# A change to a kernel

A Trainium2 kernel in Tile for eight cores. Each change is traced through the code before it is run; then its result is given, and at the end why.

## The inputs

From the reference program:

~~~python
kernel_name = 'mk_seq_postln_d1_jaxref_r4_5de41b'
~~~

The reference program's inputs, by name, type and shape, before any split over the cores:

~~~text
L0_attn_embedded: bfloat16 [8, 512, 256]
L0_attn_Wq: bfloat16 [256, 256]
L0_attn_bq: bfloat16 [256]
L0_attn_Wk: bfloat16 [256, 256]
L0_attn_bk: bfloat16 [256]
L0_attn_Wv: bfloat16 [256, 256]
L0_attn_bv: bfloat16 [256]
L0_attn_gamma: bfloat16 [256]
L0_attn_beta: bfloat16 [256]
L0_ffn_w1_w: bfloat16 [1024, 256]
L0_ffn_w1_s: bfloat16 [1024]
L0_ffn_w2_w: bfloat16 [1024, 256]
L0_ffn_w2_s: bfloat16 [1024]
L0_ffn_h1_w: bfloat16 [1024, 1024]
L0_ffn_h1_s: bfloat16 [1024]
L0_ffn_h2_w: bfloat16 [1024, 1024]
L0_ffn_h2_s: bfloat16 [1024]
L0_ffn_w3_w: bfloat16 [256, 1024]
L0_ffn_w3_s: bfloat16 [256]
~~~

## The kernel

This version passes the check below.

~~~python
import concourse.bass as bass
from concourse import mybir
from concourse.masks import make_identity
BF = mybir.dt.bfloat16
F32 = mybir.dt.float32
ACT = mybir.ActivationFunctionType
ALU = mybir.AluOpType
AX = mybir.AxisListType
def input_shard_spec():
    return {"L0_attn_embedded": (("core_a", "core_b", "hbm"), None, None)}
def kernel(tc, ins, outs):
    nc = tc.nc
    out = outs[0]
    x_d = ins["L0_attn_embedded"][0]
    SC = 1.0 / float(512.0 ** 0.5)
    EPS = 1e-5
    from contextlib import ExitStack
    with ExitStack() as es:
        cp = es.enter_context(tc.sbuf_pool(name="consts", bufs=1))
        wp = es.enter_context(tc.sbuf_pool(name="weights", bufs=1))
        ap_ = es.enter_context(tc.sbuf_pool(name="acts", bufs=1))
        pp = es.enter_context(tc.sbuf_pool(name="probs", bufs=3))
        tp = es.enter_context(tc.sbuf_pool(name="tmp", bufs=2))
        ps_s = es.enter_context(tc.psum_pool(name="ps_s", bufs=3))
        ps_t = es.enter_context(tc.psum_pool(name="ps_t", bufs=3))
        ps_a = es.enter_context(tc.psum_pool(name="ps_a", bufs=1))
        ps_m = es.enter_context(tc.psum_pool(name="ps_m", bufs=1))
        ET = mybir.EngineType
        es.enter_context(tc.manual_schedule(engines={ET.PE, ET.Activation, ET.DVE, ET.Pool, ET.SP}))
        wqP = wp.tile([128, 2, 16, 32], BF, name="wqP")
        wkP = wp.tile([128, 2, 16, 32], BF, name="wkP")
        wvP = wp.tile([128, 2, 16, 32], BF, name="wvP")
        nc.gpsimd.memset(wqP[:], 0.0)
        nc.vector.memset(wkP[:], 0.0)
        nc.gpsimd.memset(wvP[:], 0.0)
        def wload(name, d, rows, cols):
            t = wp.tile([128, cols // 128, rows], BF, name=name)
            nc.sync.dma_start_transpose(out=t[:], in_=d)
            return t
        xT = wload("xT", x_d, 512, 256)
        wqT = wload("wqT", ins["L0_attn_Wq"][:, :], 256, 256)
        wkT = wload("wkT", ins["L0_attn_Wk"][:, :], 256, 256)
        wvT = wload("wvT", ins["L0_attn_Wv"][:, :], 256, 256)
        w1T = wload("w1T", ins["L0_ffn_w1_w"][:, :], 1024, 256)
        w2T = wload("w2T", ins["L0_ffn_w2_w"][:, :], 1024, 256)
        h1T = wload("h1T", ins["L0_ffn_h1_w"][:, :], 1024, 1024)
        h2T = wload("h2T", ins["L0_ffn_h2_w"][:, :], 1024, 1024)
        w3T = wload("w3T", ins["L0_ffn_w3_w"][:, :], 256, 1024)
        brow = cp.tile([1, 2, 16, 32], BF, name="brow")
        nc.vector.memset(brow[:], 0.0)
        nc.vector.memset(brow[:, 1, :, 16:17], 1.0)
        nc.scalar.dma_start(out=brow[:, 0, :, 0:16], in_=ins["L0_attn_bq"][:].rearrange("(o h d) -> o h d", o=1, d=16))
        nc.scalar.dma_start(out=brow[:, 1, :, 0:16], in_=ins["L0_attn_bk"][:].rearrange("(o h d) -> o h d", o=1, d=16))
        bvb = cp.tile([128, 16, 32], BF, name="bvb")
        nc.gpsimd.memset(bvb[:], 0.0)
        nc.gpsimd.memset(bvb[:, :, 16:17], 1.0)
        nc.scalar.dma_start(
            out=bvb[:, :, 0:16],
            in_=ins["L0_attn_bv"][:].rearrange("(h d) -> h d", d=16).partition_broadcast(128))
        x_sb = ap_.tile([128, 4, 256], BF, name="x_sb")
        nc.gpsimd.dma_start(out=x_sb[:], in_=x_d.rearrange("(t p) c -> p t c", p=128))
        scr = cp.tile([32, 128], BF, name="scr")
        for i, n in enumerate(["w1_s", "w2_s", "h1_s", "h2_s"]):
            nc.gpsimd.dma_start(out=scr[8 * i:8 * i + 8, :], in_=ins["L0_ffn_" + n][:].rearrange("(a b) -> a b", b=128))
        gam = cp.tile([128, 256], BF, name="gam")
        bet = cp.tile([128, 256], BF, name="bet")
        w3s = cp.tile([128, 256], BF, name="w3s")
        nc.gpsimd.dma_start(out=gam[:], in_=ins["L0_attn_gamma"][:].partition_broadcast(128))
        nc.gpsimd.dma_start(out=bet[:], in_=ins["L0_attn_beta"][:].partition_broadcast(128))
        nc.gpsimd.dma_start(out=w3s[:], in_=ins["L0_ffn_w3_s"][:].partition_broadcast(128))
        ident = cp.tile([128, 128], BF, name="ident")
        make_identity(nc, ident[:])
        one1 = cp.tile([1, 1], BF, name="one1")
        nc.vector.memset(one1[:], 1.0)
        mps = [cp.tile([128, 4, 32], BF, name="mpad%d" % i) for i in range(3)]
        for m_ in mps:
            nc.vector.memset(m_[:], 0.0)
        vone = cp.tile([128, 32], BF, name="vone")
        nc.vector.memset(vone[:], 0.0)
        nc.vector.memset(vone[:, 16:17], 1.0)
        mhalf = cp.tile([128, 1], F32, name="mhalf")
        nc.vector.memset(mhalf[:], -0.5)
        def padw(P_, T_, eng):
            o, i = P_[:, :, :, 0:16], T_[:].rearrange("p a (h d) -> p a h d", d=16)
            if eng is nc.scalar:
                eng.copy(o, i)
            else:
                eng.tensor_copy(o, i)
        bps = ps_m.tile([128, 8], F32, name="mm")
        for j in range(2):
            for g in range(4):
                nc.tensor.matmul(bps[:, 4 * j + g:4 * j + g + 1],
                                 brow[:, j, 4 * g:4 * g + 4, :].rearrange("p h d -> p (h d)"), one1[:],
                                 start=True, stop=True)
        bcol = cp.tile([128, 8], F32, name="bcol")
        nc.vector.tensor_copy(bcol[:], bps[:])
        scol = cp.tile([128, 32], F32, name="scol")
        def mk_scol():
            sps = ps_m.tile([128, 32], BF, name="mm")
            nc.tensor.transpose(sps[:], scr[:], ident[0:32, 0:32])
            nc.scalar.copy(scol[:], sps[:])
        qT = ap_.tile([128, 4, 512], BF, name="qT")
        kT = ap_.tile([128, 4, 512], BF, name="kT")
        qA = ap_.tile([128, 4, 512], BF, name="qA")
        vF = ap_.tile([128, 4, 16, 32], BF, name="vF")
        vZ = ap_.tile([128, 4, 16, 32], BF, name="vZ")
        nc.gpsimd.memset(vZ[:], 0.0)
        def proj_qk(dst, wP, j, g, pool, nm, eng):
            p = pool.tile([128, 512], F32, name=nm)
            for a in range(2):
                nc.tensor.matmul(p[:], wP[:, a, 4 * g:4 * g + 4, :].rearrange("p h d -> p (h d)"), xT[:, a, :],
                                 start=(a == 0), stop=(a == 1))
            bias = bcol[:, 4 * j + g:4 * j + g + 1]
            if eng is nc.scalar:
                nc.scalar.activation(dst[:, g, :], p[:], ACT.Identity, bias=bias)
            else:
                nc.vector.tensor_scalar(out=dst[:, g, :], in0=p[:], scalar1=bias, scalar2=None, op0=ALU.add)
        def proj_v(kt):
            p = ps_t.tile([128, 512], F32, name="st")
            for a in range(2):
                nc.tensor.matmul(p[:], xT[:, a, kt * 128:(kt + 1) * 128],
                                 wvP[:, a].rearrange("p h d -> p (h d)"), start=(a == 0), stop=(a == 1))
            nc.vector.tensor_add(vF[:, kt].rearrange("p h d -> p (h d)"), p[:], bvb[:].rearrange("p h d -> p (h d)"))
            nc.gpsimd.tensor_copy(vZ[:, kt, :, 0:16], vF[:, kt, :, 0:16])
        def s_head(u, hh):
            g, qt = divmod(u, 4)
            r = slice(32 * hh, 32 * hh + 32)
            s = ps_s.tile([128, 512], F32, name="s")
            nc.tensor.matmul(s[:], qT[r, g, qt * 128:(qt + 1) * 128], kT[r, g, :], start=True, stop=True)
            nc.vector.tensor_reduce(out=mps[u % 3][:, hh, 16:17], in_=s[:], axis=AX.X, op=ALU.max, negate=True)
        def q_part(u):
            g, qt = divmod(u, 4)
            c = slice(qt * 128, qt * 128 + 128)
            p = ps_m.tile([128, 128], F32, name="mm")
            nc.tensor.matmul(p[:], mps[u % 3][:].rearrange("p h d -> p (h d)"), ident[:], start=True, stop=False)
            nc.tensor.matmul(p[:], ident[:], qT[:, g, c], start=False, stop=True)
            nc.scalar.copy(qA[:, g, c], p[:])
        avs = [None] * 4
        Ps = {}
        def t_head(u, hh):
            g, qt = divmod(u, 4)
            c = slice(qt * 128, qt * 128 + 128)
            if hh == 0:
                Ps[u] = pp.tile([128, 4, 4, 128], BF, name="P")
            r = slice(32 * hh, 32 * hh + 32)
            st = ps_t.tile([128, 4, 128], F32, name="st")
            for kt in range(4):
                nc.tensor.matmul(st[:, kt, :], kT[r, g, kt * 128:(kt + 1) * 128], qA[r, g, c], start=True, stop=True)
            nc.scalar.activation(Ps[u][:, hh], st[:], ACT.Exp, scale=SC)
        Pms = {}
        def mask(u):
            g, qt = divmod(u, 4)
            Pms[u] = pp.tile([128, 4, 128], BF, name="Pm")
            nc.gpsimd.affine_select(out=Pms[u][:], in_=Ps[u][:, :, qt, :], pattern=[[0, 4], [-1, 128]],
                                    compare_op=ALU.is_ge, fill=0.0, base=0, channel_multiplier=1)
        def av_part(u):
            g, qt = divmod(u, 4)
            if qt == 0:
                avs[g] = ps_a.tile([128, 512], F32, name="av")
            av = avs[g]
            c = slice(qt * 128, qt * 128 + 128)
            P, Pm = Ps.pop(u), Pms.pop(u)
            mms = [(kt, "F" if kt > qt else "1", False) for kt in range(4)] + [(qt, "Z", True)]
            for n, (kt, w, masked) in enumerate(mms):
                for hh in range(4):
                    r = slice(32 * hh, 32 * hh + 32)
                    W = vone[:] if w == "1" else (vF if w == "F" else vZ)[:, kt, 4 * g + hh, :]
                    nc.tensor.matmul(av[r, c], W, Pm[:, hh, :] if masked else P[:, hh, kt, :],
                                     start=(n == 0), stop=(n == 4), skip_group_check=True)
        x1 = ap_.tile([128, 4, 256], BF, name="x1")
        x1T = ap_.tile([128, 2, 512], BF, name="x1T")
        xb = ap_.tile([128, 4, 256], F32, name="xb")
        def stats(src):
            st6 = tp.tile([128, 6], F32, name="st6")
            mv = tp.tile([128, 2], F32, name="mv")
            rs = tp.tile([128, 1], F32, name="rs")
            nc.vector.bn_stats(st6[:], src)
            nc.vector.bn_aggr(mv[:], st6[:])
            nc.vector.tensor_scalar(out=rs[:], in0=mv[:, 1:2], scalar1=EPS, scalar2=None, op0=ALU.add)
            nc.gpsimd.tensor_tensor(out=rs[:], in0=rs[:], in1=mhalf[:], op=ALU.pow)
            return mv, rs
        def z_steps(g):
            T = {}
            def e(f):
                return f
            def tr():
                T["zt"] = tp.tile([128, 16, 32], F32, name="zt")
                nc.vector.transpose(out=T["zt"][:], in_=avs[g][:].rearrange("p (t j) -> p j t", j=16))
            def rec():
                T["rd"] = tp.tile([128, 16, 1], F32, name="rd")
                nc.vector.reciprocal(T["rd"][:], T["zt"][:, :, 16:17])
            def mul():
                T["y"] = tp.tile([128, 16, 16], F32, name="y")
                nc.vector.tensor_mul(T["y"][:], T["zt"][:, :, 0:16], T["rd"][:].to_broadcast([128, 16, 16]))
                T["yf"] = T["y"][:].rearrange("p j d -> p (j d)")
            def add():
                (nc.vector if g == 3 else nc.gpsimd).tensor_tensor(out=T["yf"], in0=T["yf"], in1=x_sb[:, g, :], op=ALU.add)
            def mkstats(key):
                def bn():
                    T["st6"] = tp.tile([128, 6], F32, name="st6")
                    nc.vector.bn_stats(T["st6"][:], T[key])
                def agg():
                    T["mv"] = tp.tile([128, 2], F32, name="mv")
                    nc.vector.bn_aggr(T["mv"][:], T["st6"][:])
                def rs():
                    T["rs"] = tp.tile([128, 1], F32, name="rs")
                    nc.vector.tensor_scalar(out=T["rs"][:], in0=T["mv"][:, 1:2], scalar1=EPS, scalar2=None, op0=ALU.add)
                    nc.gpsimd.tensor_tensor(out=T["rs"][:], in0=T["rs"][:], in1=mhalf[:], op=ALU.pow)
                return [bn, agg, rs]
            def n1():
                T["yn"] = tp.tile([128, 256], F32, name="yn")
                T["ynf"] = T["yn"][:]
                nc.vector.scalar_tensor_tensor(out=T["ynf"], in0=T["yf"], scalar=T["mv"][:, 0:1], in1=gam[:],
                                               op0=ALU.subtract, op1=ALU.mult)
            def n2():
                nc.vector.scalar_tensor_tensor(out=T["ynf"], in0=T["ynf"], scalar=T["rs"][:], in1=xb[:, g, :],
                                               op0=ALU.mult, op1=ALU.add)
            def n3():
                nc.vector.tensor_scalar(out=x1[:, g, :], in0=T["ynf"], scalar1=T["mv"][:, 0:1], scalar2=T["rs"][:],
                                        op0=ALU.subtract, op1=ALU.mult)
            def pt():
                T["p"] = ps_m.tile([128, 2, 128], BF, name="mm")
                for a in range(2):
                    nc.tensor.transpose(T["p"][:, a, :], x1[:, g, a * 128:(a + 1) * 128], ident[:])
            def cp_():
                nc.scalar.copy(x1T[:, :, g * 128:(g + 1) * 128], T["p"][:])
            nop = lambda: None
            if g == 3:
                return [tr, rec, mul, add] + mkstats("yf") + [n1, n2] + mkstats("ynf") + [n3, pt, cp_]
            return [tr, rec, mul, add, nop] + mkstats("yf") + [n1, n2] + mkstats("ynf") + [nop, n3, nop, pt, cp_]
        hA = ap_.tile([128, 8, 512], BF, name="hA")
        hB = ap_.tile([128, 8, 512], BF, name="hB")
        mine = ap_.tile([128, 4, 256], BF, name="mine")
        def l1(f, ot):
            tk = slice(f * 256, f * 256 + 256)
            oc = slice(ot * 128, ot * 128 + 128)
            ab = ps_s.tile([128, 2, 256], F32, name="s")
            for w, W in enumerate((w1T, w2T)):
                for a in range(2):
                    nc.tensor.matmul(ab[:, w, :], W[:, a, oc], x1T[:, a, tk], start=(a == 0), stop=(a == 1))
            si = tp.tile([128, 256], F32, name="si")
            nc.scalar.activation(si[:], ab[:, 0, :], ACT.Silu, scale=scol[:, ot:ot + 1])
            nc.vector.scalar_tensor_tensor(out=hA[:, ot, tk], in0=ab[:, 1, :], scalar=scol[:, 8 + ot:9 + ot], in1=si[:],
                                           op0=ALU.mult, op1=ALU.mult)
        def hid(f, src, W, dst, so, o2):
            tk = slice(f * 256, f * 256 + 256)
            p = ps_t.tile([128, 2, 256], F32, name="st")
            for i in range(2):
                ot = 2 * o2 + i
                for k in range(8):
                    nc.tensor.matmul(p[:, i, :], W[:, k, ot * 128:ot * 128 + 128], src[:, k, tk], start=(k == 0), stop=(k == 7))
            for i in range(2):
                ot = 2 * o2 + i
                nc.scalar.activation(dst[:, ot, tk], p[:, i, :], ACT.Gelu, scale=scol[:, so + ot:so + ot + 1])
        def w3(g):
            o = ps_s.tile([128, 256], F32, name="s")
            for k in range(8):
                nc.tensor.matmul(o[:], hA[:, k, g * 128:g * 128 + 128], w3T[:, k, :], start=(k == 0), stop=(k == 7))
            y = tp.tile([128, 256], F32, name="yo")
            nc.vector.tensor_mul(y[:], o[:], w3s[:])
            nc.vector.tensor_add(y[:], y[:], x1[:, g, :])
            mv, rs = stats(y[:])
            nc.vector.tensor_scalar(out=mine[:, g, :], in0=y[:], scalar1=mv[:, 0:1], scalar2=rs[:],
                                    op0=ALU.subtract, op1=ALU.mult)
        padw(wqP, wqT, nc.vector)
        padw(wkP, wkT, nc.scalar)
        proj_qk(qT, wqP, 0, 0, ps_s, "s", nc.scalar)
        proj_qk(kT, wkP, 1, 0, ps_t, "st", nc.vector)
        padw(wvP, wvT, nc.gpsimd)
        for hh in range(4):
            s_head(0, hh)
        proj_qk(qT, wqP, 0, 1, ps_t, "st", nc.scalar)
        for hh in range(4):
            s_head(1, hh)
            if hh == 0:
                q_part(0)
            if hh == 1:
                proj_qk(kT, wkP, 1, 1, ps_t, "st", nc.scalar)
        for kt in range(4):
            proj_v(kt)
        mk_scol()
        later = [[] for _ in range(64 + 32)]
        for i, g in enumerate((2, 3)):
            later[4 + 4 * i].append(lambda g=g: proj_qk(qT, wqP, 0, g, ps_t, "st", nc.scalar))
            later[6 + 4 * i].append(lambda g=g: proj_qk(kT, wkP, 1, g, ps_t, "st", nc.scalar))
        for g in range(4):
            later[12 * g].append(lambda g=g: nc.gpsimd.tensor_tensor(
                out=xb[:, g, :], in0=x_sb[:, g, :], in1=bet[:], op=ALU.add))
        for g in range(4):
            base = 4 * (4 * g + 4) + 3
            for i, f in enumerate(z_steps(g)):
                later[base + i].append(f)
        for u in range(17):
            for h in range(4):
                if u + 2 < 16:
                    s_head(u + 2, (h + 2) % 4)
                if u < 16:
                    t_head(u, h)
                if h == 2 and u > 0:
                    av_part(u - 1)
                if h == 1 and u + 1 < 16:
                    q_part(u + 1)
                if h == 3 and u < 16:
                    mask(u)
                for f in later[4 * u + h]:
                    f()
        fl = [f for l in later[68:] for f in l]
        def nxt():
            if fl:
                fl.pop(0)()
        every = ap_.tile([128, 8, 4, 256], BF, name="every")
        for f in range(2):
            for ot in range(8):
                l1(f, ot)
                nxt()
            for o2 in range(4):
                hid(f, hA, h1T, hB, 16, o2)
                for _ in range(4):
                    nxt()
            for o2 in range(4):
                hid(f, hB, h2T, hA, 24, o2)
            for t in range(2):
                w3(2 * f + t)
            with tc.collective(replica_groups=[list(range(8))], shared_outs=[every[:, :, 2 * f:2 * f + 2, :]], sems=1) as cc:
                (recv,) = cc.sems
                dst = every[:, :, 2 * f:2 * f + 2, :]
                cc.remote_dma_broadcast_einops(dst.rearrange("p r t c -> p r (t c)"),
                                               mine[:, 2 * f:2 * f + 2, :].rearrange("p t c -> p (t c)"),
                                               remote_sem=recv, repeat="R p f -> S p R f")
                cc.wait_inc(recv, 16, acquire=[dst])
            for r in range(8):
                nc.sync.dma_start(out=out[r][256 * f:256 * f + 256, :].rearrange("(t p) c -> p t c", p=128), in_=every[:, r, 2 * f:2 * f + 2, :])
~~~

## The check

Each version is built for the chip and then run in the instruction-level simulator with its race detector on. The run must end, and the outputs must be finite and agree with the reference within bounds. A version can fail by a data race, a semaphore race, a deadlock, NaN or inf, wrong values, a read of memory that it has not written, or a refusal by the build. The simulator fills memory that was never written with NaN and refuses most reads of bytes that still belong to an earlier tile. Tile gives a tile its slot at its first write; tiles of one tag take their slots in the order in which the code first writes them, while other ready work may be reordered; a deadlock over slots is found when the kernel is built. The race detector takes semaphore waits and drains, with what follows from them, as order. Queue order serves between TensorE's matmuls and transposes, except in the row-tile case below; on another engine it does not order a compute instruction's write after an earlier compute instruction's read, whatever the distance. It also counts as data races, when nothing orders them, two engines on one PSUM bank and 32-partition quadrant, reads included; two matmuls from different row tiles of one tiling mode into one bank and quadrant; and two Pool instructions in which different Q7 cores both read or both write the same 16 partitions, the cores being counted from each operand's start partition. A wait on an engine's compute instruction covers its earlier compute instructions. Most reads of SBUF or PSUM bytes last written under another tensor's name are refused, padding included.

## Change 1, to the kernel above

~~~diff
--- before.py
+++ after.py
@@ -22,7 +22,8 @@
         pp = es.enter_context(tc.sbuf_pool(name="probs", bufs=3))
         tp = es.enter_context(tc.sbuf_pool(name="tmp", bufs=2))
         ps_s = es.enter_context(tc.psum_pool(name="ps_s", bufs=3))
-        ps_t = es.enter_context(tc.psum_pool(name="ps_t", bufs=3))
+        ps_t = es.enter_context(tc.psum_pool(name="ps_t", bufs=2))
+        ps_f = es.enter_context(tc.psum_pool(name="ps_f", bufs=1))
         ps_a = es.enter_context(tc.psum_pool(name="ps_a", bufs=1))
         ps_m = es.enter_context(tc.psum_pool(name="ps_m", bufs=1))
         ET = mybir.EngineType
@@ -51,12 +52,12 @@
         nc.vector.memset(brow[:, 1, :, 16:17], 1.0)
         nc.scalar.dma_start(out=brow[:, 0, :, 0:16], in_=ins["L0_attn_bq"][:].rearrange("(o h d) -> o h d", o=1, d=16))
         nc.scalar.dma_start(out=brow[:, 1, :, 0:16], in_=ins["L0_attn_bk"][:].rearrange("(o h d) -> o h d", o=1, d=16))
-        bvb = cp.tile([128, 16, 32], BF, name="bvb")
-        nc.gpsimd.memset(bvb[:], 0.0)
-        nc.gpsimd.memset(bvb[:, :, 16:17], 1.0)
-        nc.scalar.dma_start(
-            out=bvb[:, :, 0:16],
-            in_=ins["L0_attn_bv"][:].rearrange("(h d) -> h d", d=16).partition_broadcast(128))
+        bvr = cp.tile([1, 16, 32], BF, name="bvr")
+        nc.vector.memset(bvr[:], 0.0)
+        nc.vector.memset(bvr[:, :, 16:17], 1.0)
+        nc.scalar.dma_start(out=bvr[:, :, 0:16], in_=ins["L0_attn_bv"][:].rearrange("(o h d) -> o h d", o=1, d=16))
+        or1 = cp.tile([1, 128], BF, name="or1")
+        nc.vector.memset(or1[:], 1.0)
         x_sb = ap_.tile([128, 4, 256], BF, name="x_sb")
         nc.gpsimd.dma_start(out=x_sb[:], in_=x_d.rearrange("(t p) c -> p t c", p=128))
         scr = cp.tile([32, 128], BF, name="scr")
@@ -95,10 +96,14 @@
         bcol = cp.tile([128, 8], F32, name="bcol")
         nc.vector.tensor_copy(bcol[:], bps[:])
         scol = cp.tile([128, 32], F32, name="scol")
+        s1h = cp.tile([128, 8], F32, name="s1h")
+        s12 = cp.tile([128, 8], F32, name="s12")
         def mk_scol():
             sps = ps_m.tile([128, 32], BF, name="mm")
             nc.tensor.transpose(sps[:], scr[:], ident[0:32, 0:32])
-            nc.scalar.copy(scol[:], sps[:])
+            nc.vector.tensor_copy(scol[:], sps[:])
+            nc.vector.tensor_scalar(out=s1h[:], in0=scol[:, 0:8], scalar1=0.5, scalar2=None, op0=ALU.mult)
+            nc.vector.tensor_mul(s12[:], s1h[:], scol[:, 8:16])
         qT = ap_.tile([128, 4, 512], BF, name="qT")
         kT = ap_.tile([128, 4, 512], BF, name="kT")
         qA = ap_.tile([128, 4, 512], BF, name="qA")
@@ -119,8 +124,9 @@
             p = ps_t.tile([128, 512], F32, name="st")
             for a in range(2):
                 nc.tensor.matmul(p[:], xT[:, a, kt * 128:(kt + 1) * 128],
-                                 wvP[:, a].rearrange("p h d -> p (h d)"), start=(a == 0), stop=(a == 1))
-            nc.vector.tensor_add(vF[:, kt].rearrange("p h d -> p (h d)"), p[:], bvb[:].rearrange("p h d -> p (h d)"))
+                                 wvP[:, a].rearrange("p h d -> p (h d)"), start=(a == 0), stop=False)
+            nc.tensor.matmul(p[:], or1[:], bvr[:].rearrange("p h d -> p (h d)"), start=False, stop=True)
+            nc.scalar.copy(vF[:, kt].rearrange("p h d -> p (h d)"), p[:])
             nc.gpsimd.tensor_copy(vZ[:, kt, :, 0:16], vF[:, kt, :, 0:16])
         def s_head(u, hh):
             g, qt = divmod(u, 4)
@@ -180,22 +186,22 @@
             nc.gpsimd.tensor_tensor(out=rs[:], in0=rs[:], in1=mhalf[:], op=ALU.pow)
             return mv, rs
         def z_steps(g):
+            fast = g in (1, 3)
             T = {}
-            def e(f):
-                return f
             def tr():
                 T["zt"] = tp.tile([128, 16, 32], F32, name="zt")
                 nc.vector.transpose(out=T["zt"][:], in_=avs[g][:].rearrange("p (t j) -> p j t", j=16))
             def rec():
                 T["rd"] = tp.tile([128, 16, 1], F32, name="rd")
                 nc.vector.reciprocal(T["rd"][:], T["zt"][:, :, 16:17])
+            eng = nc.vector if fast else nc.gpsimd
             def mul():
                 T["y"] = tp.tile([128, 16, 16], F32, name="y")
-                nc.vector.tensor_mul(T["y"][:], T["zt"][:, :, 0:16], T["rd"][:].to_broadcast([128, 16, 16]))
+                eng.tensor_tensor(out=T["y"][:], in0=T["zt"][:, :, 0:16], in1=T["rd"][:].to_broadcast([128, 16, 16]), op=ALU.mult)
                 T["yf"] = T["y"][:].rearrange("p j d -> p (j d)")
             def add():
-                (nc.vector if g == 3 else nc.gpsimd).tensor_tensor(out=T["yf"], in0=T["yf"], in1=x_sb[:, g, :], op=ALU.add)
-            def mkstats(key):
+                eng.tensor_tensor(out=T["yf"], in0=T["yf"], in1=x_sb[:, g, :], op=ALU.add)
+            def mkstats(key, nm):
                 def bn():
                     T["st6"] = tp.tile([128, 6], F32, name="st6")
                     nc.vector.bn_stats(T["st6"][:], T[key])
@@ -206,42 +212,68 @@
                     T["rs"] = tp.tile([128, 1], F32, name="rs")
                     nc.vector.tensor_scalar(out=T["rs"][:], in0=T["mv"][:, 1:2], scalar1=EPS, scalar2=None, op0=ALU.add)
                     nc.gpsimd.tensor_tensor(out=T["rs"][:], in0=T["rs"][:], in1=mhalf[:], op=ALU.pow)
-                return [bn, agg, rs]
-            def n1():
+                def nmr():
+                    T["nm"] = tp.tile([128, 1], F32, name="nm")
+                    nc.vector.scalar_tensor_tensor(out=T["nm"][:], in0=T["mv"][:, 0:1], scalar=-1.0, in1=T["rs"][:],
+                                                   op0=ALU.mult, op1=ALU.mult)
+                return [bn, agg, rs] + ([nmr] if nm else [])
+            def yn():
                 T["yn"] = tp.tile([128, 256], F32, name="yn")
                 T["ynf"] = T["yn"][:]
+            def n1f():
+                yn()
                 nc.vector.scalar_tensor_tensor(out=T["ynf"], in0=T["yf"], scalar=T["mv"][:, 0:1], in1=gam[:],
                                                op0=ALU.subtract, op1=ALU.mult)
-            def n2():
+            def n2f():
                 nc.vector.scalar_tensor_tensor(out=T["ynf"], in0=T["ynf"], scalar=T["rs"][:], in1=xb[:, g, :],
                                                op0=ALU.mult, op1=ALU.add)
-            def n3():
+            def n3f():
                 nc.vector.tensor_scalar(out=x1[:, g, :], in0=T["ynf"], scalar1=T["mv"][:, 0:1], scalar2=T["rs"][:],
                                         op0=ALU.subtract, op1=ALU.mult)
+            def n1s():
+                yn()
+                nc.scalar.activation(T["ynf"], T["yf"], ACT.Identity, bias=T["nm"][:], scale=T["rs"][:])
+            def n2s():
+                nc.gpsimd.tensor_tensor(out=T["ynf"], in0=T["ynf"], in1=gam[:], op=ALU.mult)
+                nc.gpsimd.tensor_tensor(out=T["ynf"], in0=T["ynf"], in1=xb[:, g, :], op=ALU.add)
+            def n3s():
+                nc.scalar.activation(x1[:, g, :], T["ynf"], ACT.Identity, bias=T["nm"][:], scale=T["rs"][:])
             def pt():
                 T["p"] = ps_m.tile([128, 2, 128], BF, name="mm")
                 for a in range(2):
                     nc.tensor.transpose(T["p"][:, a, :], x1[:, g, a * 128:(a + 1) * 128], ident[:])
             def cp_():
                 nc.scalar.copy(x1T[:, :, g * 128:(g + 1) * 128], T["p"][:])
-            nop = lambda: None
-            if g == 3:
-                return [tr, rec, mul, add] + mkstats("yf") + [n1, n2] + mkstats("ynf") + [n3, pt, cp_]
-            return [tr, rec, mul, add, nop] + mkstats("yf") + [n1, n2] + mkstats("ynf") + [nop, n3, nop, pt, cp_]
+            def nop():
+                pass
+            if fast:
+                return [tr, rec, mul, add] + mkstats("yf", False) + [n1f, n2f] + mkstats("ynf", False) + [n3f, pt, cp_]
+            return ([tr, rec, mul, add, nop, nop] + mkstats("yf", True) + [nop, n1s, n2s, nop, nop]
+                    + mkstats("ynf", True) + [nop, n3s, nop, pt, cp_])
         hA = ap_.tile([128, 8, 512], BF, name="hA")
         hB = ap_.tile([128, 8, 512], BF, name="hB")
         mine = ap_.tile([128, 4, 256], BF, name="mine")
-        def l1(f, ot):
+        def l1(f, ot, pool, nm):
             tk = slice(f * 256, f * 256 + 256)
             oc = slice(ot * 128, ot * 128 + 128)
-            ab = ps_s.tile([128, 2, 256], F32, name="s")
-            for w, W in enumerate((w1T, w2T)):
-                for a in range(2):
-                    nc.tensor.matmul(ab[:, w, :], W[:, a, oc], x1T[:, a, tk], start=(a == 0), stop=(a == 1))
-            si = tp.tile([128, 256], F32, name="si")
-            nc.scalar.activation(si[:], ab[:, 0, :], ACT.Silu, scale=scol[:, ot:ot + 1])
-            nc.vector.scalar_tensor_tensor(out=hA[:, ot, tk], in0=ab[:, 1, :], scalar=scol[:, 8 + ot:9 + ot], in1=si[:],
-                                           op0=ALU.mult, op1=ALU.mult)
+            T = {}
+            def mm():
+                T["ab"] = pool.tile([128, 2, 256], F32, name=nm)
+                for w, W in enumerate((w1T, w2T)):
+                    for a in range(2):
+                        nc.tensor.matmul(T["ab"][:, w, :], W[:, a, oc], x1T[:, a, tk], start=(a == 0), stop=(a == 1))
+            def act():
+                T["t"] = tp.tile([128, 256], F32, name="si", bufs=3)
+                nc.scalar.activation(T["t"][:], T["ab"][:, 0, :], ACT.Tanh, scale=s1h[:, ot:ot + 1])
+                T["b"] = tp.tile([128, 256], BF, name="sb", bufs=3)
+                nc.scalar.activation(T["b"][:], T["ab"][:, 1, :], ACT.Copy, scale=s12[:, ot:ot + 1])
+            def dve():
+                T["u"] = tp.tile([128, 256], BF, name="su", bufs=3)
+                nc.vector.scalar_tensor_tensor(out=T["u"][:], in0=T["t"][:], scalar=1.0, in1=T["ab"][:, 0, :],
+                                               op0=ALU.add, op1=ALU.mult)
+            def pool_():
+                nc.gpsimd.tensor_tensor(out=hA[:, ot, tk], in0=T["u"][:], in1=T["b"][:], op=ALU.mult)
+            return [mm, act, dve, pool_]
         def hid(f, src, W, dst, so, o2):
             tk = slice(f * 256, f * 256 + 256)
             p = ps_t.tile([128, 2, 256], F32, name="st")
@@ -252,16 +284,39 @@
             for i in range(2):
                 ot = 2 * o2 + i
                 nc.scalar.activation(dst[:, ot, tk], p[:, i, :], ACT.Gelu, scale=scol[:, so + ot:so + ot + 1])
-        def w3(g):
-            o = ps_s.tile([128, 256], F32, name="s")
-            for k in range(8):
-                nc.tensor.matmul(o[:], hA[:, k, g * 128:g * 128 + 128], w3T[:, k, :], start=(k == 0), stop=(k == 7))
-            y = tp.tile([128, 256], F32, name="yo")
-            nc.vector.tensor_mul(y[:], o[:], w3s[:])
-            nc.vector.tensor_add(y[:], y[:], x1[:, g, :])
-            mv, rs = stats(y[:])
-            nc.vector.tensor_scalar(out=mine[:, g, :], in0=y[:], scalar1=mv[:, 0:1], scalar2=rs[:],
-                                    op0=ALU.subtract, op1=ALU.mult)
+        w3S = wp.tile([128, 8, 256], BF, name="w3S")
+        def w3_mm(o, g, ks):
+            if ks[0] == 0:
+                nc.tensor.matmul(o[:], ident[:], x1[:, g, :], start=True, stop=False)
+            for k in ks:
+                nc.tensor.matmul(o[:], hA[:, k, g * 128:g * 128 + 128], w3S[:, k, :], start=False, stop=(k == 7))
+        def w3_fin(os_, gs):
+            st6 = [tp.tile([128, 6], F32, name="st6") for _ in gs]
+            mv = [tp.tile([128, 2], F32, name="mv") for _ in gs]
+            rs = [tp.tile([128, 1], F32, name="rs") for _ in gs]
+            R = range(len(gs))
+            for i in R:
+                nc.vector.bn_stats(st6[i][:], os_[i][:])
+            for i in R:
+                nc.vector.bn_aggr(mv[i][:], st6[i][:])
+            for i in R:
+                nc.vector.tensor_scalar(out=rs[i][:], in0=mv[i][:, 1:2], scalar1=EPS, scalar2=None, op0=ALU.add)
+            for i in R:
+                nc.gpsimd.tensor_tensor(out=rs[i][:], in0=rs[i][:], in1=mhalf[:], op=ALU.pow)
+            for i in R:
+                nc.vector.tensor_scalar(out=mine[:, gs[i], :], in0=os_[i][:], scalar1=mv[i][:, 0:1], scalar2=rs[i][:],
+                                        op0=ALU.subtract, op1=ALU.mult)
+        every = ap_.tile([128, 8, 4, 256], BF, name="every")
+        def send(g0, n):
+            dst = every[:, :, g0:g0 + n, :]
+            with tc.collective(replica_groups=[list(range(8))], shared_outs=[dst], sems=1) as cc:
+                (recv,) = cc.sems
+                cc.remote_dma_broadcast_einops(dst.rearrange("p r t c -> p r (t c)"),
+                                               mine[:, g0:g0 + n, :].rearrange("p t c -> p (t c)"),
+                                               remote_sem=recv, repeat="R p f -> S p R f")
+                cc.wait_inc(recv, 16, acquire=[dst])
+            for g in range(g0, g0 + n):
+                nc.sync.dma_start(out=out[:, 128 * g:128 * g + 128, :].rearrange("r p c -> p r c"), in_=every[:, :, g, :])
         padw(wqP, wqT, nc.vector)
         padw(wkP, wkT, nc.scalar)
         proj_qk(qT, wqP, 0, 0, ps_s, "s", nc.scalar)
@@ -286,10 +341,20 @@
         for g in range(4):
             later[12 * g].append(lambda g=g: nc.gpsimd.tensor_tensor(
                 out=xb[:, g, :], in0=x_sb[:, g, :], in1=bet[:], op=ALU.add))
+        for k2 in range(4):
+            later[16 + 6 * k2].append(lambda k2=k2: nc.gpsimd.tensor_tensor(
+                out=w3S[:, 2 * k2:2 * k2 + 2, :], in0=w3T[:, 2 * k2:2 * k2 + 2, :],
+                in1=w3s[:].rearrange("p (o c) -> p o c", o=1).to_broadcast([128, 2, 256]), op=ALU.mult))
+        zend = 0
         for g in range(4):
             base = 4 * (4 * g + 4) + 3
             for i, f in enumerate(z_steps(g)):
                 later[base + i].append(f)
+            if g == 1:
+                zend = base + i
+        for ot in range(8):
+            for i, f in enumerate(l1(0, ot, ps_f, "f")):
+                later[zend + 2 + 3 * ot + i].append(f)
         for u in range(17):
             for h in range(4):
                 if u + 2 < 16:
@@ -304,29 +369,36 @@
                     mask(u)
                 for f in later[4 * u + h]:
                     f()
-        fl = [f for l in later[68:] for f in l]
-        def nxt():
-            if fl:
-                fl.pop(0)()
-        every = ap_.tile([128, 8, 4, 256], BF, name="every")
-        for f in range(2):
-            for ot in range(8):
-                l1(f, ot)
-                nxt()
-            for o2 in range(4):
-                hid(f, hA, h1T, hB, 16, o2)
-                for _ in range(4):
-                    nxt()
-            for o2 in range(4):
-                hid(f, hB, h2T, hA, 24, o2)
-            for t in range(2):
-                w3(2 * f + t)
-            with tc.collective(replica_groups=[list(range(8))], shared_outs=[every[:, :, 2 * f:2 * f + 2, :]], sems=1) as cc:
-                (recv,) = cc.sems
-                dst = every[:, :, 2 * f:2 * f + 2, :]
-                cc.remote_dma_broadcast_einops(dst.rearrange("p r t c -> p r (t c)"),
-                                               mine[:, 2 * f:2 * f + 2, :].rearrange("p t c -> p (t c)"),
-                                               remote_sem=recv, repeat="R p f -> S p R f")
-                cc.wait_inc(recv, 16, acquire=[dst])
-            for r in range(8):
-                nc.sync.dma_start(out=out[r][256 * f:256 * f + 256, :].rearrange("(t p) c -> p t c", p=128), in_=every[:, r, 2 * f:2 * f + 2, :])
+        for l in later[68:]:
+            for f in l:
+                f()
+        def l1b(o2):
+            A, B = l1(1, 2 * o2, ps_s, "s"), l1(1, 2 * o2 + 1, ps_s, "s")
+            for a, b in zip(A, B):
+                a()
+                b()
+        for o2 in range(4):
+            hid(0, hA, h1T, hB, 16, o2)
+        l1b(0)
+        for o2 in range(4):
+            hid(0, hB, h2T, hA, 24, o2)
+            if o2 < 3:
+                l1b(o2 + 1)
+        hid(1, hA, h1T, hB, 16, 0)
+        oA = [ps_s.tile([128, 256], F32, name="s") for _ in range(2)]
+        for t in range(2):
+            w3_mm(oA[t], t, range(8))
+        w3_fin(oA, [0, 1])
+        send(0, 2)
+        for o2 in range(1, 4):
+            hid(1, hA, h1T, hB, 16, o2)
+        for o2 in range(4):
+            hid(1, hB, h2T, hA, 24, o2)
+        oB = [ps_s.tile([128, 256], F32, name="s") for _ in range(2)]
+        for t in range(2):
+            w3_mm(oB[t], 2 + t, range(6))
+        for t in range(2):
+            w3_mm(oB[t], 2 + t, range(6, 8))
+        w3_fin(oB, [2, 3])
+        send(2, 1)
+        send(3, 1)
~~~

### Trace

1. The hunks in order.
 - Pools: `ps_t` goes from 3 to 2 bufs, and a new `ps_f` has 1.
 - `bvb` gives way to `bvr` [1,16,32] and `or1` [1,128].
 - `mk_scol` moves to DVE and also writes `s1h` and `s12`.
 - `proj_v` adds a K=1 bias matmul and an ACT copy.
 - `z_steps` gets a fast list for g 1 and 3 and a slow list for g 0 and 2, plus tag `nm`.
 - `l1` returns four steps and uses tags `si`, `sb`, `su` with bufs=3.
 - `w3` becomes `w3_mm`, `w3_fin` and `w3S`.
 - `send` replaces the collective block.
 - `later` gains the `w3S` products and `l1(0, ...)`.
 - The tail is reordered, with `l1b`, `oA`, `oB` and three sends.

2. PSUM banks. `ps_s` 3 + `ps_t` 2 + `ps_f` 1 + `ps_a` 1 + `ps_m` 1 = 8 banks of 2 KiB. The `ab` tile is 2·256·4 = 2048 bytes, one bank. It fits exactly.

3. `proj_v`. Do all three matmuls form one group? They run start at a=0, then two without start, and the bias matmul has stop. `or1[:]` is [1,128] and `bvr` is [1,512], so the output is [128,512]. The memsets write all of `bvr` (column 16 then becomes 1.0) and the DMA fills 0:16. Column 16 of `vF` is therefore 1, as `bvb` gave before. The values hold.

4. `mk_scol` and the Silu identity. silu(s1·a)·s2·b = 0.5·s1·a·(1+tanh(0.5·s1·a))·s2·b. `act` gives tanh with scale `s1h`, `dve` gives (t+1)·a, and `sb` is b·`s12`, with `s12` = 0.5·s1·s2. The product matches. `mk_scol()` is called before the loop, so `s1h` and `s12` are written before their reads.

5. `z_steps` values. Slow: `nm` = -mean·rs, then Identity(rs·y + nm) is the normalised row; times `gam` plus `xb`. This equals the fast path's form. GpSimd operands in the slow path are `zt`, `rd`, `y`, `x_sb`, `rs`, `mhalf`, `yn`, `gam`, `xb`: all SBUF. `tr`, which reads PSUM, stays on DVE.

6. Positions of each z list, with base = 4·(4g+4)+3.
 - g=0: base 19, slow list of 24 entries; `pt` is entry 22 at 41, `cp_` at 42.
 - g=1: base 35, fast list of 15 entries: tr, rec, mul, add (0–3), bn, agg, rs (4–6), n1f, n2f (7, 8), bn, agg, rs (9–11), n3f 12, pt 13, cp_ 14. So `pt` is at 48 and `cp_` at 49; `zend` = 49.
 - g=2: base 51, `pt` at 73, `cp_` at 74.
 - g=3: base 67, `pt` at 80, `cp_` at 81.

7. Tag slots in `tmp` (bufs 2). `mv` is first written at 26, 35, 40, 45, 58, 67, 72, 77. The tile of 26 is last read by `nmr` and `n1s` work up to 30, before 40; the tile of 35 by 37, before 45. `rs`: 27, 36, 41, 46; last reads at 30 and 39. `yn` and `y` have one per g, at most two live. `zt` is likewise fine. None of these blocks.

8. The `mm` tag in `ps_m` has bufs=1, and `pt` and `q_part` share it. Does any `q_part` fall between a `pt` and its `cp_`? The loop runs `if h == 1 and u + 1 < 16: q_part(u + 1)` before `for f in later[4 * u + h]: f()`.
 - g=0: `pt` at 41 is u=10, h=1. `q_part(11)` is emitted first, then `pt`; `cp_` at 42 (h=2). The next `q_part` is at 45. Clear.
 - g=1: `pt` at 48 is u=12, h=0. `cp_` at 49 is u=12, h=1, where `q_part(13)` is emitted first (13 < 16). So the order in code is: transposes into `T["p"]`, then `q_part(13)` with a new "mm" tile, then `cp_`.
 - g=2 and g=3: 73 and 80 lie past the last `q_part` (u=14, index 57). Clear.

9. The g=1 case followed through the engines. `T["p"]` occupies the only "mm" slot from the transposes at 48. The slot is released after all accessors of the tile, of which the last is `nc.scalar.copy(x1T[:, :, g * 128:(g + 1) * 128], T["p"][:])` in `cp_`. `q_part(13)` starts with `nc.tensor.matmul(p[:], mps[u % 3]...`, the first write of the next "mm" tile, so PE waits for `cp_`. On ACT, `nc.scalar.copy(qA[:, g, c], p[:])` of `q_part(13)` is emitted ahead of `cp_` and waits for that matmul. ACT's queue is strict FIFO (the Trainium skill's TensorE page on queue depths), so `cp_` cannot pass it once so ordered. The chain closes: PE matmul → `cp_` → ACT copy of `qA` → PE matmul.

10. Could the scheduler lift `cp_` ahead of the `qA` copy? `es.enter_context(tc.manual_schedule(engines={ET.PE, ET.Activation, ET.DVE, ET.Pool, ET.SP}))` names ACT and PE among the engines held to the written order, as its name says. Its body is not printed, and that is the one doubt. Under the old lists, g=1 had `pt` at 51 and `cp_` at 52, with q_parts at 49 and 53, so the old code never put a `q_part` between the two.

11. `ps_f`, bufs 1. For ot=0: mm at 51, act 52, dve 53, pool_ 54; ot=1: mm at 54. The last reader of `ab` is `dve` at 53, before 54. The last is ot=7: mm 72, pool_ 75; `later` has 96 lists. No block. ACT and DVE both read the `ab` bank, in `act` (Copy) and `dve`; Tile serialises a same-bank pair of two engines.

12. `x1T` for `l1(0, ...)`: tokens 0–255 need `cp_` of g 0 (42) and g 1 (49), both before 51 in code. Ordered.

13. The tail. `l1b` holds two "s" tiles of three; each pair's readers are emitted before the next pair. `oA` and `oB` hold two each, both read by `w3_fin` before later writes. `hA` tokens 0–255 are rewritten by `hid(0, hB, ...)` after `hid(0, hA, ...)` has read them. `w3S` products sit at 16, 22, 28 and 34, and `w3_mm` reads much later. `x1` enters through `ident` with start=True, and `w3s` is folded into `w3S`. Sound.

14. Sends. Each covers `every[:, :, g0:g0+n, :]` with its own semaphore, 16 expected as before, and the groups 0–1, 2 and 3 are disjoint. The `out` writes are disjoint by g.

15. Weighing. The certain fault under written order is the cycle at index 49: one "mm" slot, `q_part(13)` between `pt` and `cp_` of g=1. It is met when the build resolves slots, before any simulated access. The remaining doubt is how strictly the manual schedule holds ACT's order. The forecast is a deadlock.

Verdict before the run: it deadlocks (chance of passing: 12 in 100).

### Result

The version deadlocked.

~~~text
concourse.bass_interp.DeadlockException: Deadlock detected!
Tile mm_1140 (needed by I-1141, InstMatmult from kernel.py::141) is waiting for a slot of tag 'mm' (without tag= or offset=, a tile's tag is its name) of pool 'ps_m' (bufs=1); all of that tag's slots are held by mm_1128.
If the tiles on a line above must be live at the same time, raise bufs= for their tag or give some of them another tag.
Core 0, ins I-1142, InstMatmult from kernel.py::142 deadlocked waiting for instruction I-1141, InstMatmult from kernel.py::141 to start in instruction I-1142
Core 0, ins I-1143, InstTensorCopy from kernel.py::143 deadlocked waiting for instruction I-1142, InstMatmult from kernel.py::142 to complete in instruction I-1143
Core 0, ins I-1144, InstTensorCopy from kernel.py::246 deadlocked waiting for instruction I-1143, InstTensorCopy from kernel.py::143 to start in instruction I-1144
Core 0, ins I-1146, InstMatmult from kernel.py::135 deadlocked waiting for instruction I-1142, InstMatmult from kernel.py::142 to start in instruction I-1146
Core 0, ins I-1147, InstTensorReduce from kernel.py::136 deadlocked waiting for instruction I-1146, InstMatmult from kernel.py::135 to complete in instruction I-1147
Core 0, ins I-1149, InstMatmult from kernel.py::154 deadlocked waiting for instruction I-1146, InstMatmult from kernel.py::135 to start in instruction I-1149
Core 0, ins I-1150, InstMatmult from kernel.py::154 deadlocked waiting for instruction I-1149, InstMatmult from kernel.py::154 to start in instruction I-1150
Core 0, ins I-1151, InstMatmult from kernel.py::154 deadlocked waiting for instruction I-1149, InstMatmult from kernel.py::154 to start in instruction I-1151
Core 0, ins I-1152, InstMatmult from kernel.py::154 deadlocked waiting for instruction I-1151, InstMatmult f
~~~

## Trying a fix

Step 9 found it: `mm_1128` is `T["p"]` of g=1, `mm_1140` the tile of `q_part(13)`, I-1141 its first matmul, I-1143 its `qA` copy, I-1144 `cp_`. The message is cut. A `nop` before `pt` puts both steps between `q_part(13)` and `q_part(14)`, without another bank.

~~~diff
--- before.py
+++ after.py
@@ -248,5 +248,5 @@
                 pass
             if fast:
-                return [tr, rec, mul, add] + mkstats("yf", False) + [n1f, n2f] + mkstats("ynf", False) + [n3f, pt, cp_]
+                return [tr, rec, mul, add] + mkstats("yf", False) + [n1f, n2f] + mkstats("ynf", False) + [n3f, nop, pt, cp_]
             return ([tr, rec, mul, add, nop, nop] + mkstats("yf", True) + [nop, n1s, n2s, nop, nop]
                     + mkstats("ynf", True) + [nop, n3s, nop, pt, cp_])
~~~

For g=1, `pt` now comes at 49, after `q_part(13)`, and `cp_` at 50, ahead of `q_part(14)` at 53. `zend` becomes 50, so `l1(0, ...)` runs from 52 to 76 and still follows both `x1T` copies. For g=3 the pair sits at 81 and 82, inside 96 lists. PSUM stays at eight banks. The unreached tail and its three sends could hide a second fault, but no slot cycle appears there. Chance of passing: 88 in 100.

The patched version passed the check.

The run confirms that one more entry in the fast list removes the cycle and that the values, the tail and the sends pass the check; the patched version was not run on a chip. It cures the fault with the change otherwise whole. It gives up one position: the last steps of g=1, all of `l1(0, ...)` and the last steps of g=3 are written one index later. For g=3 the shift was not needed.

## Why change 1 failed

The rule, from the message and the code: a slot is freed only after its tile's last reader, and here that reader was queued on ACT behind the reader of the tile's successor. With one slot, the successor can never start.

In the passing kernel the old list for g=1 placed `pt` at 51 and `cp_` at 52, between the `q_part` calls at 49 and 53. Nothing else kept them apart.

On a chip. The build stops while the instructions are being ordered, so no program exists and nothing reaches a chip.

The trace in hindsight. Steps 6, 8 and 9 decided it, and they hold: the list positions, the `q_part(13)` call between `pt` and `cp_`, and the wait chain closing on one slot. The old positions recount as 35+16 = 51 and 35+17 = 52. Step 7 has a false detail: `n1s` reads `nm` and `rs`, not `mv`, so the `mv` tile of 26 is last read by `nmr` at 28; its conclusion is unaffected.

Step 10 left open whether the scheduler could lift `cp_` ahead of the `qA` copy, since the body of `manual_schedule` is not printed. The message settles it here: `cp_` waits for that copy "to start". What the trace concluded about values, PSUM banks and sends is supported by the patched version, which keeps those lines.

To carry over. When a change shortens or shifts a list of steps placed at indices of a hand-ordered loop, recompute where each tile of a single-slot tag is first written and last read, and look for another user of that tag emitted between them, counting calls that precede the list within the same iteration. It deadlocks if the last read, or anything that read waits for, is queued behind an instruction that waits for that user.
